# Attention, top-six autocorrelation and two gated feed-forward layers on 1024 rows

A Trainium2 kernel in raw Bass, and a series of changes to it. Each change is traced through the code, then its result is given.

The kernel runs attention over 1024 rows of width 512, and then takes the rows in four chunks of two 128-row blocks through a feed-forward layer, an autocorrelation that weights six lags, and a second feed-forward layer. PE multiplies fp16 or bf16 pieces of fp32 values into PSUM; ACT and DVE take the results out and, with Pool, normalise them and split them into pieces again, and SP moves and transposes data by DMA. Most SBUF buffers printed here are `room(...)` views of one `arena` at fixed KiB offsets, so buffers of different phases share addresses. Each engine runs its own program, and semaphores order them: a `Chain` for dependent DVE instructions, counts such as `nat_ready` and `prodp_ready` between engines, and `tr_done`, `tables_loaded` and others for DMAs. The tables `ROWS_AT` to `BACK_AT` place the autocorrelation stages among the feed-forward blocks, and `banks_free` makes each stage wait until the results of the stage before it have left PSUM banks 2 and 3.

## The inputs

The reference program's inputs, by name, type and shape:

~~~text
L0_attn_x: float32 [1, 1024, 512]
L0_attn_Wq: float32 [512, 512]
L0_attn_Wkv: float32 [512, 256]
L0_attn_Wo: float32 [512, 512]
L0_attn_bo: float32 [512]
L0_ffn_gate_t: int32 [1792, 512]
L0_ffn_up_t: int32 [1792, 512]
L0_ffn_down_t: int32 [512, 1792]
L0_ffn_gate_s: float32 [1792]
L0_ffn_up_s: float32 [1792]
L0_ffn_down_s: float32 [512]
L1_ffn_gate_w: float32 [1376, 512]
L1_ffn_up_w: float32 [1376, 512]
L1_ffn_down_w: float32 [512, 1376]
L1_ffn_gate_a: float32 [16, 512]
L1_ffn_gate_b: float32 [1376, 16]
L1_ffn_up_a: float32 [16, 512]
L1_ffn_up_b: float32 [1376, 16]
L1_ffn_down_a: float32 [16, 1376]
L1_ffn_down_b: float32 [512, 16]
~~~

## The kernel

This version passes the check below. Parts that the changes do not touch are left out, as marked.

~~~python
from contextlib import ExitStack
import concourse.bass as bass
from concourse import mybir
P = 128
T, D = 1024, 512
NT, ND = T // P, D // P
H, G, HD = 32, 8, 16
REP = H // G
TERMS = ((0, 0), (0, 1), (1, 0), (1, 1), (0, 2), (2, 0))
QROWS = HD * len(TERMS)
MROWS = 3
RING = 3
LEAD = 6
UNITS = REP * (NT // 2) * 3
NEG = -1.0e30
LN_EPS = 1.0e-5
FF0, FF1, RANK = 1792, 1376, 16
N0, N1 = FF0 // P, -(-FF1 // P)
TAIL = FF1 - (N1 - 1) * P
FF1P = N1 * P
LAGS = D // 2 + 1
TOPK = 6
SENT = -3.0e38
PICKED = 3.0e38
NCH, SUB = 4, 2
CH = T // NCH
FORWARD = ((0, 0), (0, 1), (1, 2), (1, 3), (2, 0), (2, 1), (3, 2), (3, 3))
BACK = (((0, 0), (2, D // 2), 0), ((1, D), (3, D + D // 2), D // 2))
F32, F16, BF16, I32 = mybir.dt.float32, mybir.dt.float16, mybir.dt.bfloat16, mybir.dt.int32
ALU = mybir.AluOpType
ACT = mybir.ActivationFunctionType
def row_tile(pos):
    return NT - 1 - (pos - LEAD) % NT
def unit(pos, h, c):
    before = sum(REP * len(chunks(row_tile(i))) for i in range(pos))
    return before + len(chunks(row_tile(pos))) * h + c
def chunks(qt):
    if qt < NT // 2:
        return [(0, (qt + 1) * P, True)]
    return [(0, D, False), (D, (qt + 1) * P, True)]
EARLY_UNITS = REP * len(chunks(row_tile(0)))
AHEAD_UNITS = UNITS + unit(LEAD, 0, 0)
class Chain:
    def __init__(self, engine, sem, base=0):
        self.engine, self.sem, self.n = engine, sem, base
    def later(self, instruction):
        self.n = self.n + 1
        instruction.then_inc(self.sem, 1)
    def settle(self):
        self.engine.wait_ge(self.sem, self.n)
    def __call__(self, instruction):
        self.later(instruction)
        self.settle()
def build(nc, x_in, Wq, Wkv, Wo, bo, gate_t, up_t, down_t, gate_s, up_s, down_s,
          gate_w, up_w, down_w, gate_a, gate_b, up_a, up_b, down_a, down_b, dft, power, inverse, out):
    with ExitStack() as ctx:
        def sb(name, shape, dt=F32):
            return ctx.enter_context(nc.sbuf_tensor(name, shape, dt))
        def sem(name):
            return ctx.enter_context(nc.semaphore(name))
        def dram(name, shape, dt=F32):
            return nc.dram_tensor(name, shape, dt, kind="Internal").ap()
        ARENA = 202.5
        arena = sb("arena", [P, int(ARENA * 256)])
        def room(kib, shape, dt=F32):
            n = 1
            for k in shape:
                n *= k
            words = -(-n * (4 if dt in (F32, I32) else 2) // 4)
            start = int(kib * 256)
            assert start + words <= ARENA * 256
            v = arena[:, start:start + words]
            v = v if dt == F32 else v.bitcast(dt)
            names = "abcd"[:len(shape)]
            if len(shape) > 1:
                v = v.rearrange("p (" + " ".join(names) + ") -> p " + " ".join(names),
                                **{names[i]: shape[i] for i in range(len(shape))})
            return v
# ... lines 79 to 96 left out
        wq = room(80, [ND, D])
        wkv = room(88, [ND, 2 * G * HD])
        wk = room(92, [ND, P])
        xnt = room(96, [ND, T])
        xn = room(152, [NT, D])
        prep_p = [room(at, [2, D]) for at in (28, 32, 128, 132)]
        prep_n = [room(at, [4, D], F16) for at in (192, 198, 112, 116)]
        row_late = room(172, [D])
        prep_pw = room(188.25, [FF1])
        prep_dp = room(193.625, [FF1])
        prep_dn = room(117.5, [2, FF1P], F16)
        dft_sb = room(16, [2, len(FORWARD), P], F16)
        pow_sb = room(20, [2, ND, LAGS], F16)
        inv_sb = [room(24.25, [2 * D], F16), room(199, [2 * D], F16)]
        picked = room(26.25, [D + 2])
        spec = [room(28.5, [ND, CH]), room(32.5, [ND, CH])]
        w1d = room(37, [2, N1, D], F16)
        w1g = room(80, [2, ND, FF1], F16)
        w1u = room(101.5, [2, ND, FF1], F16)
        xt = room(123, [NCH, 2, ND, CH], F16)
        y = room(139, [SUB, D])
        u_sb = room(143, [2, CH])
        sg = room(145, [2, CH])
        hs = room(147, [2, CH])
        hid = room(149, [2, 2, CH], F16)
        top = room(151, [SUB, 8])
        wspec = room(152, [ND, CH])
        wback = room(152, [SUB, D])
        sqp = room(156, [2, 2, ND, CH], F16)
        wt = room(164, [2, ND, CH], F16)
        sq = room(168, [2, 2, CH])
        corr = room(172, [SUB, D + 2])
        expc = room(176.25, [SUB, D])
        nat = room(180.25, [2, SUB, 2, D], F16)
        mx = sb("mx", [P, REP, NT])
        mx2 = sb("mx2", [P, REP, NT // 2])
# ... lines 133 to 150 left out
        ps = ctx.enter_context(nc.psum_tensor("ps", [P, 8, 512], F32))
        def s_bank(g, u):
            if isinstance(g, int) and EARLY_UNITS <= UNITS * g + u < AHEAD_UNITS:
                return ps[:, (UNITS * g + u) % 4, :]
            return ps[:, u % 2, :]
# ... lines 156 to 177 left out
        def rsqrt(link, n):
            v, r = var[:, 0:n], rstd[:, 0:n]
            link(nc.vector.tensor_scalar(r.bitcast(I32), v.bitcast(I32), -0.5, float(0x5F3759DF), ALU.mult, ALU.add))
            for _ in range(3):
                link(nc.vector.tensor_tensor(nw[:, 0, 0:n], r, r, ALU.mult))
                link(nc.vector.scalar_tensor_tensor(out=nw[:, 1, 0:n], in0=nw[:, 0, 0:n], scalar=-0.5, in1=v,
                                                    op0=ALU.mult, op1=ALU.mult))
                link(nc.vector.scalar_tensor_tensor(out=r, in0=nw[:, 1, 0:n], scalar=1.5, in1=r,
                                                    op0=ALU.add, op1=ALU.mult))
        XS, WS, TS = 2.0 ** 10, 2.0 ** 8, 2.0 ** 10
        EXPONENT = 0x7F800000
# ... lines 189 to 242 left out
        NB = 2 * N1 + ND
        A_AT = (0, D, 2 * D)
        NA = 2 * D + FF1
# ... lines 246 to 249 left out
        lora_bs = room(56.5, [NB, P], BF16)
        lora_bt = room(63, [NB, P], BF16)
        lora_b = room(69.5, [NB, RANK])
        lora_bres = room(71.25, [NB, RANK])
        lora_out = room(176, [4, D])
        lora_w = room(152, [4, D])
        lora_jobs = [(m, n, 0) for m in range(2) for n in range(N1)] + [(2, n, j) for n in range(ND) for j in range(4)]
        TILES = NCH * (N0 + N1)
        FIRST1 = NCH * N0
        ROWS_AT = (26, 46, 66, 77)
        CORR_AT = (28, 49, 68, 78)
        LAGS_AT = (33, 56, 69, 81)
        SPEC_AT = (40, 61, 73, 85)
        PROD_AT = (45, 63, 75, 87)
        BACK_AT = (48, 65, 76, 88)
        def place(n):
            if n < FIRST1:
                return 0, n // N0, n % N0
            return 1, (n - FIRST1) // N1, (n - FIRST1) % N1
        def rows_of(n):
            layer, _, ht = place(n)
            return TAIL if layer and ht == N1 - 1 else P
        def is_last(n):
            layer, _, ht = place(n)
            return ht == (N0, N1)[layer] - 1
        def order_of(n):
            layer, c, _ = place(n)
            return NCH * layer + c
        def y_bank(k, i):
            return (6, 4)[k % 2] + i
        def height(m, n):
            return TAIL if m < 2 and n == N1 - 1 else P
        def sp_early(sp):
            sp.dma_start(sc0[:, 0, :], gate_s.rearrange("(n p) -> p n", p=P), allow_slow_non_contiguous=True).then_inc(scales0_loaded, 16)
            sp.dma_start(sc0[:, 1, :], up_s.rearrange("(n p) -> p n", p=P), allow_slow_non_contiguous=True).then_inc(scales0_loaded, 16)
            sp.dma_start(row_b[:, :], bo.rearrange("(a d) -> a d", a=1).broadcast_to([P, D])).then_inc(rows_loaded, 16)
        def sp_tables(sp):
            sp.dma_start(dft_sb, dft.rearrange("i (c p) n -> p i c n", p=P)).then_inc(tables_loaded, 16)
            sp.dma_start(pow_sb, power.rearrange("i (c p) n -> p i c n", p=P)).then_inc(tables_loaded, 16)
        def sp_lora(sp):
            full = (N1 - 1) * P
            for m, b in enumerate((gate_b, up_b)):
                sp.dma_start(lora_b[:, m * N1:(m + 1) * N1 - 1, :], b[0:full, :].rearrange("(n p) r -> p n r", p=P)).then_inc(lora_in, 16)
                sp.dma_start(lora_b[0:TAIL, (m + 1) * N1 - 1, :], b[full:FF1, :]).then_inc(lora_in, 16)
            sp.dma_start(lora_b[:, 2 * N1:NB, :], down_b.rearrange("(n p) r -> p n r", p=P)).then_inc(lora_in, 16)
            for at, a in zip(A_AT, (gate_a, up_a, down_a)):
                sp.dma_start(lora_a[0:RANK, at:at + a.shape[1]], a).then_inc(lora_in, 16)
        def sp_lora_stack(sp):
            sp.wait_ge(lora_split, 1)
            sp.dma_start_transpose(lora_bt[:, :, :], lora_bs.rearrange("p n c -> p (n c)")).then_inc(lora_stacked, 16)
            for t, (_, piece) in enumerate(TERMS):
                sp.dma_start(lora_at[RANK * t:RANK * (t + 1), :], lora_ap[0:RANK, piece, :]).then_inc(lora_stacked, 16)
        def lora_tile(w, m, n, j):
            if m < 2:
                return w[m][n * P:n * P + height(m, n), :]
            return w[2][n * P:(n + 1) * P, j * (FF1 // 4):(j + 1) * (FF1 // 4)]
        def sp_weights0(sp, i):
            sp.wait_ge(w0_cast[i], 16)
            sp.dma_start_transpose((w0g, w0u, w0d)[i], w16_d[i]).then_inc(w0_loaded[i], 16)
        def p_of(ht):
            return ht % 4 if ht < 10 else 0
        def p_loads(ht):
            return sum(p_of(k) == p_of(ht) for k in range(ht + 1))
        def hidden_load(sp, ht):
            h, b = height(0, ht), p_of(ht)
            sp.dma_start(prep_p[b][0:h, :, :], lora_d[:, ht * P:ht * P + h, :].rearrange("m p d -> p m d")).then_inc(prep_loaded[b], 16)
        def hidden_store(sp, ht, then_load=None):
            h = height(0, ht)
            sp.wait_ge(prep_done, 2 * (ht + 1))
            sp.dma_start(w1n_d[:, ht * P:ht * P + h, :].rearrange("i p d -> p i d"), prep_n[ht % 4][0:h, :, :]).then_inc(prep_stored[ht % 4], 16)
            if then_load:
                hidden_load(sp, then_load)
        def down_load(sp, o):
            sp.dma_start(prep_dp, lorad_d[o * P:(o + 1) * P, :]).then_inc(pd_loaded, 16)
        def down_store(sp, o):
            sp.wait_ge(pd_done, o + 1)
            sp.dma_start(w1dn_d[:, o * P:(o + 1) * P, :].rearrange("i p n -> p i n"), prep_dn).then_inc(pd_stored, 16)
            if o + 1 < ND:
                down_load(sp, o + 1)
        USES = [("attn", 0), ("attn", 1), ("attn", 2), ("ffn", 0), ("attn", 3), ("lags", 0), ("ffn", 1), ("rolled", 0),
                ("lags", 1), ("ffn", 2), ("rolled", 1), ("lags", 2), ("ffn", 3), ("rolled", 2), ("lags", 3), ("rolled", 3)]
        def use_of(kind, c):
            return USES.index((kind, c))
        def transposes(sp, kind, c):
            use = use_of(kind, c)
            dst = wt if kind == "lags" else xt[:, c]
            for i in range(SUB):
                sp.wait_ge(nat_ready, SUB * use + i + 1)
                sp.dma_start_transpose(dst.rearrange("p i c n -> p (i c) n")[:, :, i * P:(i + 1) * P],
                                       nat[:, use % 2, i, :, :].rearrange("p i d -> p (i d)")).then_inc(tr_done[use], 16)
        def w1_transpose(sp, dst, i, loaded):
            sp.dma_start_transpose(dst, w1n_d[i]).then_inc(w1_loaded[loaded], 16)
        def w1d_transposes(sp, n0, n1, loaded):
            for piece in range(2):
                sp.dma_start_transpose(w1d[:, piece, n0:n1, :], w1dn_d[piece, :, n0 * P:n1 * P]).then_inc(w1_loaded[loaded], 16)
        def sp_rest(sp):
# ... lines 346 to 350 left out
            sp.wait_ge(o_free, SUB * 3)
            sp.dma_start(row_b[:, :], down_s.rearrange("(a d) -> a d", a=1).broadcast_to([P, D])).then_inc(rows_loaded, 16)
            hidden_store(sp, 8, 10)
            hidden_store(sp, 9)
            hidden_store(sp, 10)
            sp.wait_ge(exps_ready, 1)
            sp.dma_start(pw_d.rearrange("(n p) -> p n", p=P), pw1[:, :], allow_slow_non_contiguous=True).then_inc(pw_stored, 16)
            for b in range(4):
                sp.wait_ge(prep_stored[b], 16 * len(range(b, N1, 4)))
            sp.dma_start(inv_sb[0], inverse[0]).then_inc(tables_loaded, 16)
            down_load(sp, 0)
            sp.dma_start(inv_sb[1], inverse[1]).then_inc(inverse_loaded, 16)
            sp.wait_ge(pw_stored, 16)
            sp.dma_start(prep_pw[:, :], pw_d[0:FF1].rearrange("(a n) -> a n", a=1).broadcast_to([P, FF1])).then_inc(pw_loaded, 16)
            w1_transpose(sp, w1g[:, 0], 0, 0)
            transposes(sp, "ffn", 0)
            w1_transpose(sp, w1g[:, 1], 1, 0)
            transposes(sp, "attn", 3)
            down_store(sp, 0)
            w1_transpose(sp, w1u[:, 0], 2, 1)
            down_store(sp, 1)
            transposes(sp, "lags", 0)
            transposes(sp, "ffn", 1)
            down_store(sp, 2)
# ... lines 375 to 381 left out
            w1d_transposes(sp, 0, W1D_CUT, 2)
            transposes(sp, "lags", 1)
            w1d_transposes(sp, W1D_CUT, N1, 3)
            transposes(sp, "ffn", 2)
# ... lines 386 to 391 left out
            transposes(sp, "rolled", 2)
            transposes(sp, "lags", 3)
            out_store(sp, 0)
            transposes(sp, "rolled", 3)
# ... lines 396 to 399 left out
        def out_store(sp, c):
            sp.wait_ge(x_done, c + 1)
            sp.dma_start(out[0].rearrange("(t p) d -> p t d", p=P)[:, SUB * c:SUB * (c + 1), :],
                         x[:, SUB * c:SUB * (c + 1), :]).then_inc(out_done, 16)
        def moments(link):
            link.settle()
            for i in range(SUB):
                link.later(nc.vector.bn_aggr(mv[:, i, :], stats[:, i, :]))
            link.settle()
            link(nc.vector.tensor_scalar(var[:, 0:SUB], mv[:, 0:SUB, 1], LN_EPS, None, ALU.add))
            rsqrt(link, SUB)
        def normalised(link, of, to):
            for i in range(SUB):
                link.later(nc.vector.tensor_scalar(to[:, i, :], of[:, i, :], mv[:, i, 0:1], rstd[:, i:i + 1],
                                                   ALU.subtract, ALU.mult))
            link.settle()
        def shifted(link, c, to, first=False):
            was = shift[:, SUB * c:SUB * (c + 1)]
            link(nc.vector.scalar_tensor_tensor(out=was if first else moved[:, :], in0=mv[:, 0:SUB, 0], scalar=-1.0, in1=rstd[:, 0:SUB],
                                                op0=ALU.mult, op1=ALU.mult))
            if not first:
                link(nc.vector.tensor_tensor(to, was, moved[:, :], ALU.add))
        def row_stats(link, of):
            for i in range(SUB):
                link.later(nc.vector.bn_stats(stats[:, i, :], of[:, i, :]))
        def added(link, c, first=False):
            for i in range(SUB):
                xi = x[:, SUB * c + i, :]
                link.later(nc.vector.scalar_tensor_tensor(out=xi, in0=y[:, i, :], scalar=rstd[:, i:i + 1], in1=xi,
                                                          op0=ALU.mult, op1=ALU.add))
            shifted(link, c, shift[:, SUB * c:SUB * (c + 1)], first)
            row_stats(link, x[:, SUB * c:SUB * (c + 1), :])
            moments(link)
            link(nc.vector.tensor_scalar(rstd[:, 0:SUB], rstd[:, 0:SUB], XS, None, ALU.mult))
        def normalised_rows(link, c, to):
            normalised(link, x[:, SUB * c:SUB * (c + 1), :], to)
        def after_attention(dve, link, c):
            for i in range(SUB):
                n = SUB * c + i
                dve.wait_ge(o_ready, n + 1)
                bias = row_b[:, :] if c < 3 else row_late
                nc.vector.tensor_tensor(y[:, i, :], ps[:, OUT_BANK[c] + i, :], bias, ALU.add).then_inc(o_free, 1)
                dve.wait_ge(o_free, n + 1)
                link.later(nc.vector.bn_stats(stats[:, i, :], y[:, i, :]))
            moments(link)
            added(link, c, True)
            normalised_rows(link, c, y)
            pieces(dve, link, use_of("attn", c))
        def scaled_rows(dve, link, k):
            for i in range(SUB):
                n = SUB * k + i
                dve.wait_ge(y_ready, n + 1)
                nc.vector.tensor_tensor(y[:, i, :], ps[:, y_bank(k, i), :], row_b[:, :], ALU.mult).then_inc(y_free, 1)
                dve.wait_ge(y_free, n + 1)
                link.later(nc.vector.bn_stats(stats[:, i, :], y[:, i, :]))
        def ffn_added(dve, link, c):
            dve.wait_ge(rows_loaded, 32)
            scaled_rows(dve, link, c)
            moments(link)
            added(link, c)
        def ffn_pieces(dve, link, c):
            normalised_rows(link, c, expc)
            fold(link, expc)
            pieces(dve, link, use_of("ffn", c))
        def after_ffn(dve, link, c):
            ffn_added(dve, link, c)
            ffn_pieces(dve, link, c)
        def rolled(dve, link, c):
            unfold(dve, link, c)
            row_stats(link, y)
            moments(link)
            added(link, c)
            normalised_rows(link, c, y)
            pieces(dve, link, use_of("rolled", c))
        def last_norm(dve, link, c):
            dve.wait_ge(drow_loaded, 16)
            scaled_rows(dve, link, NCH + c)
            moments(link)
            shifted(link, c, moved[:, :])
            for i in range(SUB):
                link.later(nc.vector.tensor_scalar(y[:, i, :], y[:, i, :], rstd[:, i:i + 1], moved[:, i:i + 1], ALU.mult, ALU.add))
            link.settle()
            xc = x[:, SUB * c:SUB * (c + 1), :]
            nc.vector.tensor_tensor(xc, xc, y, ALU.add).then_inc(x_done, 1)
            dve.wait_ge(x_done, c + 1)
        H2 = D // 2
        def fold(link, of):
            low, top_half = of[:, :, 0:H2], of[:, :, H2:D]
            link.later(nc.vector.tensor_tensor(y[:, :, 0:H2], low, top_half, ALU.add))
            link(nc.vector.tensor_tensor(y[:, :, H2:D], low, top_half, ALU.subtract))
        def unfold(dve, link, c):
            dve.wait_ge(back_taken, SUB * (c + 1))
            even, odd = wback[:, :, 0:H2], wback[:, :, H2:D]
            link.later(nc.vector.tensor_tensor(y[:, :, 0:H2], even, odd, ALU.add))
            nc.vector.tensor_tensor(y[:, :, H2:D], even, odd, ALU.subtract).then_inc(unfolded, 1)
            link.settle()
            dve.wait_ge(unfolded, c + 1)
        def pieces(dve, link, use):
            if use > 1:
                dve.wait_ge(tr_done[use - 2], 16 * SUB)
            for i in range(SUB):
                link.later(nc.vector.tensor_copy(nat[:, use % 2, i, 0, :], y[:, i, :]))
            link.settle()
            for i in range(SUB):
                nc.vector.tensor_tensor(nat[:, use % 2, i, 1, :], y[:, i, :], nat[:, use % 2, i, 0, :], ALU.subtract).then_inc(nat_ready, 1)
            dve.wait_ge(nat_ready, SUB * (use + 1))
        def exponent(link, to, of, least):
            link(nc.vector.tensor_scalar(to.bitcast(I32), of.bitcast(I32), EXPONENT, None, ALU.bitwise_and))
            link(nc.vector.tensor_scalar(to, to, least, None, ALU.max))
        def inverse_of(link, to, of, shift):
            link(nc.vector.tensor_scalar(to.bitcast(I32), of.bitcast(I32), -1.0, float((254 + shift) << 23), ALU.mult, ALU.add))
        def lora_pieces(dve, link):
            dve.wait_ge(lora_in, 16 * 8)
# ... lines 513 to 526 left out
            link.settle()
            nc.vector.tensor_tensor(ap[2], ar, ap[1], ALU.subtract).then_inc(lora_split, 1)
        def scales0(dve, link):
            dve.wait_ge(scales0_loaded, 32)
# ... lines 531 to 541 left out
            for ht in range(N0):
                nc.vector.tensor_scalar(w0d[:, ht, :], w0d[:, ht, :], ex0[:, 0, ht:ht + 1], None, ALU.mult).then_inc(scales0_ready, 1)
        def hidden_tiles(dve, tiles):
            for ht in tiles:
# ... lines 546 to 559 left out
                for m in range(2):
                    nc.vector.scalar_tensor_tensor(out=q[0:h, 2 * m + 1, :], in0=p[:, m, :], scalar=ie1[0:h, m, :],
                                                   in1=q[0:h, 2 * m, :], op0=ALU.mult, op1=ALU.subtract).then_inc(prep_done, 1)
        PREP_LINKS = 6
        def hidden_scales(dve, link):
# ... lines 565 to 568 left out
            link(nc.vector.tensor_tensor(pw1[:, :], e1[:, 0, :], e1[:, 1, :], ALU.mult))
            nc.vector.tensor_scalar(pw1[:, :], pw1[:, :], 32.0, None, ALU.mult).then_inc(exps_ready, 1)
        def prepare_down(dve, link, o):
            v, e, ie, high, low = prep_dp, f1[:, o:o + 1], ie1[:, 0, :], prep_dn[:, 0, 0:FF1], prep_dn[:, 1, 0:FF1]
# ... lines 573 to 582 left out
            link(nc.vector.tensor_scalar(high, v, ie, None, ALU.mult))
            nc.vector.scalar_tensor_tensor(out=low, in0=v, scalar=ie, in1=high, op0=ALU.mult, op1=ALU.subtract).then_inc(pd_done, 1)
            dve.wait_ge(pd_done, o + 1)
            if o == ND - 1:
                nc.vector.tensor_scalar(f1[:, :], f1[:, :], 1.0 / WS, None, ALU.mult).then_inc(f1_ready, 1)
        def peaks(dve, link, c):
            if c == 0:
                link(nc.vector.memset(corr[:, :, D:D + 2], SENT))
            for i in range(SUB):
                k = SUB * c + i
                dve.wait_ge(c_ready, k + 1)
                cr, p = corr[:, i, :], ps[:, 2 + i, :]
                link.later(nc.vector.tensor_scalar(cr[:, 0:LAGS], p[:, 0:LAGS], 2.0 ** -14, None, ALU.mult))
                nc.vector.tensor_scalar(cr[:, LAGS:D], p[:, D - LAGS:0:-1], 2.0 ** -14, None, ALU.mult).then_inc(corr_taken, 1)
                link.settle()
                dve.wait_ge(corr_taken, k + 1)
                link(nc.vector.max(out=top[:, i, :], in_=cr[:, 0:D]))
                link(nc.vector.tensor_scalar(ntop[:, i:i + 1], top[:, i, 0:1], -1.0, None, ALU.mult))
                nc.vector.memset(top[:, i, TOPK:8], SENT).then_inc(top_ready, 1)
            dve.wait_ge(top_ready, SUB * (c + 1))
        def lag_weights(dve, link, c):
            for i in range(SUB):
                k = SUB * c + i
                link(nc.vector.match_replace(out=picked[:, :], in_to_replace=top[:, i, :], in_values=corr[:, i, :], imm_value=PICKED))
                dve.wait_ge(e_ready, k + 1)
                nc.vector.scalar_tensor_tensor(out=expc[:, i, :], in0=picked[:, 0:D], scalar=PICKED, in1=expc[:, i, :],
                                               op0=ALU.is_equal, op1=ALU.mult).then_inc(pick_done, 1)
                dve.wait_ge(pick_done, k + 1)
            fold(link, expc)
            pieces(dve, link, use_of("lags", c))
            r = rsum[:, SUB * c:SUB * (c + 1)]
            link(nc.vector.reciprocal(r, wsum[:, SUB * c:SUB * (c + 1)]))
            nc.vector.tensor_scalar(r, r, 2.0 ** -22, None, ALU.mult).then_inc(sums_ready, 1)
        def spectra(dve, link, c):
            dve.wait_ge(wf_taken, 2 * (c + 1))
            dve.wait_ge(sqp_ready, 2 * (c + 1))
            half = ND // 2
            t = y.rearrange("p i (a n) -> p (i a) n", a=2)
            for j in range(half):
                a, b = spec[c % 2][:, j, :], spec[c % 2][:, half + j, :]
                al, be = wspec[:, j, :], wspec[:, half + j, :]
                link.later(nc.vector.tensor_tensor(t[:, 0, :], a, al, ALU.mult))
                link.later(nc.vector.tensor_tensor(t[:, 1, :], b, be, ALU.mult))
                link.later(nc.vector.tensor_tensor(t[:, 2, :], a, be, ALU.mult))
                link.later(nc.vector.tensor_tensor(t[:, 3, :], b, al, ALU.mult))
                link.settle()
                if j == 0:
                    link.later(nc.vector.scalar_tensor_tensor(out=a, in0=t[:, 1, :], scalar=notdc[:, 0:1], in1=t[:, 0, :],
                                                              op0=ALU.mult, op1=ALU.add))
                    link(nc.vector.tensor_tensor(b, t[:, 2, :], t[:, 3, :], ALU.subtract))
                    nc.vector.tensor_copy(b[0:1, :], t[0:1, 1, :]).then_inc(prod_ready, 1)
                else:
                    link.later(nc.vector.tensor_tensor(a, t[:, 0, :], t[:, 1, :], ALU.add))
                    nc.vector.tensor_tensor(b, t[:, 2, :], t[:, 3, :], ALU.subtract).then_inc(prod_ready, 1)
                    link.settle()
                dve.wait_ge(prod_ready, half * c + j + 1)
# ... lines 639 to 677 left out
        def lora_bank(k):
            return 6 + k % 2 if k < LORA_LATE[0] else 4 + (k - LORA_LATE[0]) % 4
        def lora_load(act, k):
            src = lora_tile((gate_w, up_w, down_w), *lora_jobs[k])
            act.dma_start(lora_w[0:src.shape[0], k % 4, 0:src.shape[1]], src).then_inc(lora_w_loaded[k % 4], 16)
        def lora_store(act, k):
            act.wait_ge(lora_added, k + 1)
            dst = lora_tile((lora_d[0], lora_d[1], lorad_d), *lora_jobs[k])
            act.dma_start(dst, lora_out[0:dst.shape[0], k % 4, 0:dst.shape[1]]).then_inc(lora_stored[k % 4], 16)
            if k + 4 < len(lora_jobs):
                lora_load(act, k + 4)
# ... lines 689 to 697 left out
        LORA_IN = {j: range(4 * (j - 2), 4 * (j - 1)) for j in range(2, 1 + ND)}
        LORA_LATE = range(LORA_IN[ND][-1] + 1, len(lora_jobs))
        def all_lora_stored(engine):
            for k in range(4):
                engine.wait_ge(lora_stored[k], 16 * len(lora_jobs[k::4]))
        def down_read(engine, n):
            if is_last(n):
                engine.wait_ge(y_ready, SUB * (order_of(n) + 1))
            else:
                engine.wait_ge(down_done, n + 1 - order_of(n))
# ... lines 708 to 734 left out
        def act_high(act, n):
            h, b = rows_of(n), n % 2
            act.wait_ge(hs_ready, n + 1)
            if n >= 2:
                down_read(act, n - 2)
            nc.scalar.copy(hid[0:h, 0, b, :], hs[0:h, b, :]).then_inc(hi_ready, 1)
        def halves(bank):
            return ps[:, bank, :].rearrange("p (f n) -> p f n", f=2)
# ... lines 743 to 753 left out
                nc.scalar.copy(sqp[:, c % 2, 0, 2 * j:2 * j + 2, :], sq[:, j]).then_inc(sqh_ready, 1)
        def lag_terms(act, c):
            for i in range(SUB):
                k = SUB * c + i
                act.wait_ge(top_ready, k + 1)
                nc.scalar.activation(etop[:, 0:TOPK], top[:, i, 0:TOPK], ACT.Exp, bias=ntop[:, i:i + 1],
                                     accum_out=wsum[:, k:k + 1]).then_inc(act_chain, 1)
                act.wait_ge(act_chain, k + 1)
                if c:
                    act.wait_ge(nat_ready, SUB * (use_of("lags", c - 1) + 1))
                nc.scalar.activation(expc[:, i, :], corr[:, i, 0:D], ACT.Exp, bias=ntop[:, i:i + 1]).then_inc(e_ready, 1)
        act_chain = sem("act_chain")
        def weight_spectrum_take(act, c):
            if c:
                act.wait_ge(unfolded, c)
            for j in range(2):
                act.wait_ge(wf_ready, 2 * c + j + 1)
                nc.scalar.activation(wspec[:, 2 * j:2 * j + 2, :], halves(2 + j), ACT.Copy, scale=16.0 / TS).then_inc(wf_taken, 1)
        def product_high(act, c):
            act.wait_ge(c_ready, SUB * (c + 1))
            for j in range(2):
                act.wait_ge(prod_ready, 2 * c + j + 1)
                nc.scalar.copy(sqp[:, c % 2, 0, j:ND:2, :], spec[c % 2][:, j:ND:2, :]).then_inc(prodh_ready, 1)
        def back_take(act, c):
            act.wait_ge(sums_ready, c + 1)
            for i in range(SUB):
                k = SUB * c + i
                act.wait_ge(b_ready, k + 1)
                nc.scalar.activation(wback[:, i, :], ps[:, 2 + i, :], ACT.Copy, scale=rsum[:, k:k + 1]).then_inc(back_taken, 1)
        def pool_lora(pool):
            for k, (m, n, j) in enumerate(lora_jobs):
# ... lines 785 to 787 left out
                nc.gpsimd.tensor_tensor(lora_out[0:h, k % 4, 0:w], lora_out[0:h, k % 4, 0:w], lora_w[0:h, k % 4, 0:w],
                                        ALU.add).then_inc(lora_added, 1)
        def pool_rest(pool):
            for n in range(TILES):
# ... lines 792 to 800 left out
        def power_low(pool, c):
            for j in range(2):
                pool.wait_ge(sqh_ready, 2 * c + j + 1)
                nc.gpsimd.tensor_tensor(sqp[:, c % 2, 1, 2 * j:2 * j + 2, :], sq[:, j], sqp[:, c % 2, 0, 2 * j:2 * j + 2, :],
                                        ALU.subtract).then_inc(sqp_ready, 1)
        def product_low(pool, c):
            for j in range(2):
                pool.wait_ge(prodh_ready, 2 * c + j + 1)
                nc.gpsimd.tensor_tensor(sqp[:, c % 2, 1, j:ND:2, :], spec[c % 2][:, j:ND:2, :], sqp[:, c % 2, 0, j:ND:2, :],
                                        ALU.subtract).then_inc(prodp_ready, 1)
        def pool_product(pool, n):
            h, b = rows_of(n), n % 2
# ... lines 813 to 818 left out
        def pool_low(pool, n):
            h, b = rows_of(n), n % 2
            pool.wait_ge(hi_ready, n + 1)
            nc.gpsimd.tensor_tensor(hid[0:h, 1, b, :], hs[0:h, b, :], hid[0:h, 0, b, :], ALU.subtract).then_inc(hid_ready, 1)
        TWO = ((0, 0), (0, 1))
        THREE = ((0, 0), (0, 1), (1, 0))
# ... lines 825 to 833 left out
        OUT_BANK = (4, 6, 4, 2)
# ... lines 835 to 838 left out
            def out_rows(c, i, chunks_of_ctx):
                for kt in chunks_of_ctx:
                    last = nc.tensor.matmul(ps[:, OUT_BANK[c] + i, :], ctxt[:, kt, (SUB * c + i) * P:(SUB * c + i + 1) * P], wo[:, kt, :],
                                            start=kt == 0, stop=kt == ND - 1)
                return last
# ... lines 844 to 875 left out
        STAGES = sorted([(at[c], s, c) for s, at in enumerate((ROWS_AT, CORR_AT, SPEC_AT, BACK_AT)) for c in range(NCH)])
        def banks_free(pe, stage, c):
            at = [(s, k) for _, s, k in STAGES].index((stage, c))
            if at == 0:
                pe.wait_ge(o_free, SUB * 4)
            else:
                _, before, k = STAGES[at - 1]
                pe.wait_ge((sq_ready, corr_taken, wf_taken, back_taken)[before], 2 * (k + 1))
        def folded(ft):
            return [(n, kt) for n, (f, kt) in enumerate(FORWARD) if f == ft]
        def forward(pe, x_of, ready):
            for ft in range(ND):
                product(pe, ps[:, 2 + ft // 2, CH * (ft % 2):CH * (ft % 2 + 1)], lambda w, k: dft_sb[:, w, k[0], :],
                        lambda r, k: x_of[:, r, k[1], :], ready if ft % 2 else None, folded(ft))
        def rows_spectrum(pe, c):
            pe.wait_ge(tables_loaded, 48)
            pe.wait_ge(tr_done[use_of("ffn", c)], 16 * SUB)
            banks_free(pe, 0, c)
            forward(pe, xt[:, c], f_ready)
        def correlate(pe, c):
            pe.wait_ge(sqp_ready, 2 * (c + 1))
            banks_free(pe, 1, c)
            for i in range(SUB):
                product(pe, ps[:, 2 + i, 0:LAGS], lambda w, kt: sqp[:, c % 2, w, kt, i * P:(i + 1) * P],
                        lambda r, kt: pow_sb[:, r, kt, :], c_ready)
        def weight_spectra(pe, c):
            pe.wait_ge(tr_done[use_of("lags", c)], 16 * SUB)
            banks_free(pe, 2, c)
            forward(pe, wt, wf_ready)
        def back(pe, c):
            pe.wait_ge(inverse_loaded, 16)
            pe.wait_ge(prodp_ready, 2 * (c + 1))
            banks_free(pe, 3, c)
            for i in range(SUB):
                for *parts, to in BACK:
                    product(pe, ps[:, 2 + i, to:to + D // 2], lambda w, k: sqp[:, c % 2, w, k[0], i * P:(i + 1) * P],
                            lambda r, k: inv_sb[r][:, k[1]:k[1] + D // 2], b_ready if to else None, parts)
        def product(pe, to, lhs, rhs, ready, parts=range(ND)):
            for kt in parts:
                for w, r in THREE:
                    last = nc.tensor.matmul(to, lhs(w, kt), rhs(r, kt), start=(kt, w, r) == (parts[0], 0, 0),
                                            stop=(kt, w, r) == (parts[-1], 1, 0))
            if ready:
                last.then_inc(ready, 1)
        def pe_hidden(pe, n):
            layer, c, ht = place(n)
            h, b = rows_of(n), n % 2
            if ht == 0:
                pe.wait_ge(tr_done[use_of(("attn", "rolled")[layer], c)], 16 * SUB)
            if n == FIRST1:
                pe.wait_ge(w1_loaded[0], 32)
# ... lines 927 to 931 left out
            for o in range(2):
                w = ((lambda p: w0g, lambda p: w0u), (lambda p: w1g[:, p], lambda p: w1u[:, p]))[layer][o]
                for kt in range(ND):
                    for t in terms:
# ... lines 936 to 962 left out
        def for_groups(eng, body):
            body(eng, 0, 0)
            with eng.Fori(1, G - 2) as g:
                body(eng, g, 1)
            body(eng, G - 2, G - 2)
            body(eng, G - 1, G - 1)
        HOPS = (("den", 0), ("den", 1), ("max", 0), ("den", 2), ("max", 1), ("den", 3), ("max", 2))
        RECIPROCAL_STEP, NORM_STEP, OUT_STEP = 2, 4, (0, 1)
        def load_q(sp, g):
            for s, (qp, _) in enumerate(TERMS):
                src = qp_d[qp].rearrange("(g h d) t -> g d h t", g=G, h=REP)
                sp.dma_start(qt6[HD * s:HD * (s + 1), g % RING, :, :], src[g]).then_inc(qt_loaded, 16)
# ... lines 975 to 987 left out
        def den_hop(sp, g, hop):
# ... lines 989 to 997 left out
            else:
                sp.wait_ge(rec_stored, 16 * (g + 1))
                for h in range(REP):
                    sp.dma_start(recb[32 * h:32 * h + 32, :], rec_d[g, h:h + 1, :].broadcast_to([32, T])).then_inc(rec_loaded, 16)
        def ctx_store(sp, g, upper, stored=None):
            sp.wait_ge(ctx_ready, g + 1)
            for h in range(REP):
                at = REP * HD * upper + HD * h
                sp.dma_start(ctxt[at:at + HD, g - ND * upper, :], ctxn[32 * h:32 * h + HD, :]).then_inc(stored or ctx_stored, 16)
        def sp_group(sp, g, shape, upper=0, w0=None):
            if shape < G - 2:
                if shape > 0:
# ... lines 1010 to 1034 left out
        def normalise(pool, g):
            pool.wait_ge(rec_loaded, 16 * REP * (g + 1))
            if not isinstance(g, int) or g > 0:
                pool.wait_ge(ctx_stored, 16 * REP * g)
            nc.gpsimd.tensor_tensor(ctxn[:, :], osb[:, :], recb[:, :], ALU.mult).then_inc(ctx_ready, 1)
# ... lines 1040 to 1052 left out
        def row_max(dve, g, pos, first):
            qt = row_tile(pos)
            for h in range(REP):
                for c, (k0, k1, diagonal) in enumerate(chunks(qt)):
# ... lines 1057 to 1059 left out
                    if diagonal:
# ... lines 1061 to 1066 left out
                        nc.vector.tensor_tensor_reduce(
                            out=junk[:, h, 0:w], in0=s_bank(g, u)[:, 0:w], in1=strip[:, D - w:D], scale=1.0, scalar=3.0 * NEG,
                            op0=ALU.add, op1=ALU.max, accum_out=to).then_inc(s_taken, 1)
                    else:
                        nc.vector.reduce_max(mx[:, h, qt:qt + 1], s_bank(g, u)[:, 0:w],
                                             mybir.AxisListType.X).then_inc(s_taken, 1)
        def max_pieces(dve, g):
# ... lines 1074 to 1083 left out
            n(nc.vector.tensor_copy(p3[:, 1], mr[:, :, :]))
            nc.vector.tensor_tensor(p3[:, 2], mr[:, :, :], p3[:, 1], ALU.subtract).then_inc(m3_ready, 1)
            dve.wait_ge(m3_ready, g + 1)
        max_chain = sem("max_chain")
        def ahead(g, kt, shape):
            n = NT + kt + LEAD
            if shape + n // NT >= G:
                return None
            return g + n // NT, n % NT
        def reciprocals(dve, g):
            dve.wait_ge(den_loaded, 16 * (g + 1))
            if not isinstance(g, int) or g > 0:
                dve.wait_ge(rec_stored, 16 * g)
            nc.vector.reciprocal(recs[:, :], dens[:, :]).then_inc(rec_ready, 1)
# ... lines 1098 to 1106 left out
        def take_o(act, g):
            act.wait_ge(pv_done, NT * (g + 1))
            if not isinstance(g, int) or g > 0:
                act.wait_ge(ctx_ready, g)
            nc.scalar.copy(osb[:, :], o_flat).then_inc(o_taken, 1)
# ... lines 1112 to 1147 left out
        def row_ranges(kt):
            return [(max(q, kt * P), q + 2 * P) for q in range(T - 2 * P, kt * P - 2 * P, -2 * P)]
# ... lines 1150 to 1182 left out
        SUM_SLOTS = ((2,), (3, 4, 6, 7), (3, 4, 6, 7), (3, 5, 7), (1, 2, 3), (2, 3), (2, 3), (2,))
# ... lines 1184 to 1260 left out
        def _(dve):
# ... lines 1262 to 1277 left out
            for t in range(NT):
                nc.vector.tensor_scalar(xn[:, t, :], x[:, t, :], mv[:, t, 0:1], rstd[:, t:t + 1],
                                        ALU.subtract, ALU.mult).then_inc(xn_ready, 1)
            lora_pieces(dve, link)
            for j in range(1 + ND):
# ... lines 1283 to 1287 left out
                nc.vector.tensor_tensor(res[:, b, :], ps[:, 2 + 2 * b:4 + 2 * b, :].rearrange("p b n -> p (b n)"), pc[0][:, b, :],
                                        ALU.subtract).then_inc(res_ready, 1)
                dve.wait_ge(res_ready, j + 1)
                link(nc.vector.tensor_copy(pc[1][:, b, :], res[:, b, :]))
                nc.vector.tensor_tensor(pc[2][:, b, :], res[:, b, :], pc[1][:, b, :], ALU.subtract).then_inc(pieces_ready, 1)
            for pos in range(1, NT):
                row_max(dve, 0, pos, True)
# ... lines 1295 to 1363 left out
            def early_scores():
                g, *rest = early.pop(0)
                scores(pe, g, *rest, g == 0)
# ... lines 1367 to 1382 left out
                def between(i):
                    if j in LORA_IN and i < len(LORA_IN[j]):
                        lora_job(pe, LORA_IN[j][i], *lora_jobs[LORA_IN[j][i]])
                    if j == ND:
                        early_scores()
# ... lines 1388 to 1405 left out
    def angle(a, b):
        return 2 * np.pi * (np.outer(a, b) % D) / D
    def in_pieces(a):
        high = a.astype(np.float16)
        return np.stack([high, (a - high).astype(np.float16)])
# ... lines 1411 to 1424 left out
_INS = ["L0_attn_x", "L0_attn_Wq", "L0_attn_Wkv", "L0_attn_Wo", "L0_attn_bo",
# ... lines 1426 to 1428 left out
_OUTS = [((1, T, D), "float32")]
def kernel(**inputs):
# ... lines 1431 to 1436 left out
    def give(name, a):
        arrays[name] = a
        args.append(nc.dram_tensor(name, a.shape, _mybir.dt.from_np(a.dtype), kind="ExternalInput").ap())
# ... lines 1440 to 1443 left out
    for i, (shape, dtype) in enumerate(_OUTS):
        args.append(nc.dram_tensor(f"out_{i}_dram", shape, _mybir.dt.from_np(_np.dtype(dtype)), kind="ExternalOutput").ap())
# ... lines 1446 to 1449 left out
~~~

## The check

Each version is built for the chip and then run in the instruction-level simulator with its race detector on. The run must end, and the outputs must be finite and agree with the reference within bounds. A version can fail by a data race (a PSUM bank conflict among them), a semaphore race, a deadlock, NaN or inf, wrong values, a read of memory that it has not written, or a refusal by the build. The simulator fills memory that was never written with NaN and refuses most reads of bytes that still belong to an earlier tile.

## Change 1, to the kernel above

~~~diff
--- before.py
+++ after.py
@@ -760,7 +760,7 @@
                                      accum_out=wsum[:, k:k + 1]).then_inc(act_chain, 1)
                 act.wait_ge(act_chain, k + 1)
                 if c:
-                    act.wait_ge(nat_ready, SUB * (use_of("lags", c - 1) + 1))
+                    act.wait_ge(pick_done, k - 1)
                 nc.scalar.activation(expc[:, i, :], corr[:, i, 0:D], ACT.Exp, bias=ntop[:, i:i + 1]).then_inc(e_ready, 1)
         act_chain = sem("act_chain")
         def weight_spectrum_take(act, c):
@@ -903,7 +903,6 @@
             banks_free(pe, 2, c)
             forward(pe, wt, wf_ready)
         def back(pe, c):
-            pe.wait_ge(inverse_loaded, 16)
             pe.wait_ge(prodp_ready, 2 * (c + 1))
             banks_free(pe, 3, c)
             for i in range(SUB):
~~~

The change makes `lag_terms` wait on `pick_done` at `k - 1` instead of on `nat_ready` before it writes `expc`, and removes the `inverse_loaded` wait from `back`. Two things are to be checked: whether every DVE read of the previous chunk's `expc`, `fold` included, is finished before ACT rewrites it, and whether both halves of `inv_sb` are ordered before the matmuls of `back`.

With `k = SUB * c + i`, `pick_done` at `k - 1` marks the pick that rewrote `expc[:, i, :]` for chunk c-1. `fold(link, expc)` reads after both picks, so that count alone leaves it open. `act.wait_ge(top_ready, k + 1)` closes it. `corr` and `top` hold one chunk, so DVE runs `lag_weights` of chunk c-1, which reads them, before `peaks` of chunk c, which rewrites them and raises `top_ready`. The last instruction of `fold` goes through `link(...)`, which settles, so its reads end before `peaks` starts.

`inv_sb[0]` is the third DMA on `tables_loaded`, and `rows_spectrum` waits for all 48. `inv_sb[1]` goes out on SP over 128 rows, hence 16 engines, ahead of `transposes(sp, "ffn", 0)`, which also has 128 rows on both sides. By the Trainium skill, "DMA: Bandwidth & Descriptors", an engine's increment lands after every earlier write from that engine. `rows_spectrum` for chunk 0 waits for all 32 increments of those transposes, and `back` uses products of that spectrum, so both halves are loaded.

Verdict: it passes the check.

Result: the version passed the check.

## Change 2, on top of change 1

~~~diff
--- before.py
+++ after.py
@@ -103,11 +103,12 @@
         prep_n = [room(at, [4, D], F16) for at in (192, 198, 112, 116)]
         row_late = room(172, [D])
         prep_pw = room(188.25, [FF1])
-        prep_dp = room(193.625, [FF1])
+        prep_dp = room(112, [FF1])
         prep_dn = room(117.5, [2, FF1P], F16)
         dft_sb = room(16, [2, len(FORWARD), P], F16)
         pow_sb = room(20, [2, ND, LAGS], F16)
-        inv_sb = [room(24.25, [2 * D], F16), room(199, [2 * D], F16)]
+        inv_sb = room(194, [2, 2 * D], F16)
+        high = room(24.25, [SUB, D // 2])
         picked = room(26.25, [D + 2])
         spec = [room(28.5, [ND, CH]), room(32.5, [ND, CH])]
         w1d = room(37, [2, N1, D], F16)
@@ -256,12 +257,12 @@
         lora_jobs = [(m, n, 0) for m in range(2) for n in range(N1)] + [(2, n, j) for n in range(ND) for j in range(4)]
         TILES = NCH * (N0 + N1)
         FIRST1 = NCH * N0
-        ROWS_AT = (26, 46, 66, 77)
-        CORR_AT = (28, 49, 68, 78)
+        ROWS_AT = (26, 46, 65, 77)
+        CORR_AT = (28, 49, 67, 78)
         LAGS_AT = (33, 56, 69, 81)
         SPEC_AT = (40, 61, 73, 85)
-        PROD_AT = (45, 63, 75, 87)
-        BACK_AT = (48, 65, 76, 88)
+        PROD_AT = (46, 64, 76, 87)
+        BACK_AT = (48, 65, 77, 88)
         def place(n):
             if n < FIRST1:
                 return 0, n // N0, n % N0
@@ -357,9 +358,8 @@
             sp.dma_start(pw_d.rearrange("(n p) -> p n", p=P), pw1[:, :], allow_slow_non_contiguous=True).then_inc(pw_stored, 16)
             for b in range(4):
                 sp.wait_ge(prep_stored[b], 16 * len(range(b, N1, 4)))
-            sp.dma_start(inv_sb[0], inverse[0]).then_inc(tables_loaded, 16)
             down_load(sp, 0)
-            sp.dma_start(inv_sb[1], inverse[1]).then_inc(inverse_loaded, 16)
+            sp.dma_start(inv_sb, inverse.rearrange("i p n -> p i n")).then_inc(inverse_loaded, 16)
             sp.wait_ge(pw_stored, 16)
             sp.dma_start(prep_pw[:, :], pw_d[0:FF1].rearrange("(a n) -> a n", a=1).broadcast_to([P, FF1])).then_inc(pw_loaded, 16)
             w1_transpose(sp, w1g[:, 0], 0, 0)
@@ -408,9 +408,9 @@
             link.settle()
             link(nc.vector.tensor_scalar(var[:, 0:SUB], mv[:, 0:SUB, 1], LN_EPS, None, ALU.add))
             rsqrt(link, SUB)
-        def normalised(link, of, to):
-            for i in range(SUB):
-                link.later(nc.vector.tensor_scalar(to[:, i, :], of[:, i, :], mv[:, i, 0:1], rstd[:, i:i + 1],
+        def normalised(link, of):
+            for i in range(SUB):
+                link.later(nc.vector.tensor_scalar(y[:, i, :], of[:, i, :], mv[:, i, 0:1], rstd[:, i:i + 1],
                                                    ALU.subtract, ALU.mult))
             link.settle()
         def shifted(link, c, to, first=False):
@@ -431,8 +431,8 @@
             row_stats(link, x[:, SUB * c:SUB * (c + 1), :])
             moments(link)
             link(nc.vector.tensor_scalar(rstd[:, 0:SUB], rstd[:, 0:SUB], XS, None, ALU.mult))
-        def normalised_rows(link, c, to):
-            normalised(link, x[:, SUB * c:SUB * (c + 1), :], to)
+        def normalised_rows(link, c):
+            normalised(link, x[:, SUB * c:SUB * (c + 1), :])
         def after_attention(dve, link, c):
             for i in range(SUB):
                 n = SUB * c + i
@@ -443,7 +443,7 @@
                 link.later(nc.vector.bn_stats(stats[:, i, :], y[:, i, :]))
             moments(link)
             added(link, c, True)
-            normalised_rows(link, c, y)
+            normalised_rows(link, c)
             pieces(dve, link, use_of("attn", c))
         def scaled_rows(dve, link, k):
             for i in range(SUB):
@@ -458,8 +458,8 @@
             moments(link)
             added(link, c)
         def ffn_pieces(dve, link, c):
-            normalised_rows(link, c, expc)
-            fold(link, expc)
+            normalised_rows(link, c)
+            fold(link)
             pieces(dve, link, use_of("ffn", c))
         def after_ffn(dve, link, c):
             ffn_added(dve, link, c)
@@ -469,7 +469,7 @@
             row_stats(link, y)
             moments(link)
             added(link, c)
-            normalised_rows(link, c, y)
+            normalised_rows(link, c)
             pieces(dve, link, use_of("rolled", c))
         def last_norm(dve, link, c):
             dve.wait_ge(drow_loaded, 16)
@@ -483,10 +483,11 @@
             nc.vector.tensor_tensor(xc, xc, y, ALU.add).then_inc(x_done, 1)
             dve.wait_ge(x_done, c + 1)
         H2 = D // 2
-        def fold(link, of):
-            low, top_half = of[:, :, 0:H2], of[:, :, H2:D]
-            link.later(nc.vector.tensor_tensor(y[:, :, 0:H2], low, top_half, ALU.add))
-            link(nc.vector.tensor_tensor(y[:, :, H2:D], low, top_half, ALU.subtract))
+        def fold(link):
+            low, top_half = y[:, :, 0:H2], y[:, :, H2:D]
+            link(nc.vector.tensor_copy(high, top_half))
+            link(nc.vector.tensor_tensor(top_half, low, high, ALU.subtract))
+            link(nc.vector.tensor_tensor(low, low, high, ALU.add))
         def unfold(dve, link, c):
             dve.wait_ge(back_taken, SUB * (c + 1))
             even, odd = wback[:, :, 0:H2], wback[:, :, H2:D]
@@ -605,10 +606,10 @@
                 k = SUB * c + i
                 link(nc.vector.match_replace(out=picked[:, :], in_to_replace=top[:, i, :], in_values=corr[:, i, :], imm_value=PICKED))
                 dve.wait_ge(e_ready, k + 1)
-                nc.vector.scalar_tensor_tensor(out=expc[:, i, :], in0=picked[:, 0:D], scalar=PICKED, in1=expc[:, i, :],
+                nc.vector.scalar_tensor_tensor(out=y[:, i, :], in0=picked[:, 0:D], scalar=PICKED, in1=expc[:, i, :],
                                                op0=ALU.is_equal, op1=ALU.mult).then_inc(pick_done, 1)
                 dve.wait_ge(pick_done, k + 1)
-            fold(link, expc)
+            fold(link)
             pieces(dve, link, use_of("lags", c))
             r = rsum[:, SUB * c:SUB * (c + 1)]
             link(nc.vector.reciprocal(r, wsum[:, SUB * c:SUB * (c + 1)]))
@@ -903,12 +904,13 @@
             banks_free(pe, 2, c)
             forward(pe, wt, wf_ready)
         def back(pe, c):
+            pe.wait_ge(inverse_loaded, 16)
             pe.wait_ge(prodp_ready, 2 * (c + 1))
             banks_free(pe, 3, c)
             for i in range(SUB):
                 for *parts, to in BACK:
                     product(pe, ps[:, 2 + i, to:to + D // 2], lambda w, k: sqp[:, c % 2, w, k[0], i * P:(i + 1) * P],
-                            lambda r, k: inv_sb[r][:, k[1]:k[1] + D // 2], b_ready if to else None, parts)
+                            lambda r, k: inv_sb[:, r, k[1]:k[1] + D // 2], b_ready if to else None, parts)
         def product(pe, to, lhs, rhs, ready, parts=range(ND)):
             for kt in parts:
                 for w, r in THREE:
~~~

The change moves `prep_dp` and `inv_sb`, loads `inv_sb` in one DMA counted on `inverse_loaded`, folds `y` in place through `high`, and shifts some stage positions. Two things are to be checked: whether the increments of `tables_loaded` reach the 48 that `rows_spectrum` waits for, and whether `prep_dp` at its new address is disjoint from `w1u[:, 0]` while both are in use.

`sp_tables` issues two DMAs on `tables_loaded`, 32 in all, and the third now counts on `inverse_loaded`. `rows_spectrum` still waits for 48, so PE parks there. That is one fault, but a deadlock shows only when every engine has stopped, and SP goes on: its next waits are `pw_stored` at 16, `nat_ready` up to 10, for uses 3 and 4, and `pd_done` at 1, none of which takes a result of `rows_spectrum`.

`prep_dp` is 1376 fp32 words from 112 KiB, up to 117.375. `w1u` starts at 101.5, and one piece is 4 x 1376 fp16, 10.75 KiB, so `w1u[:, 0]` ends at 112.25. They share 0.25 KiB.

`down_store(sp, 0)` waits for `pd_done` at 1 and ends with `down_load(sp, 1)`, which writes `prep_dp`. The next line, `w1_transpose(sp, w1u[:, 0], 2, 1)`, waits for nothing. The Trainium skill, "DMA: Bandwidth & Descriptors", gives data descriptors on one queue no barrier, so two unordered DMAs write the same bytes: a data race.

Verdict: it fails with a data race.

Result: the version failed with a data race.

~~~text
RaceCondition: Single-core race (core 0)
WRITE(arena) without proper synchronization with prior op WRITE(arena) that updates pd_loaded to 32, but this WRITE only waited on pd_loaded >= 16. Both are SDMA packets (numbered per (queue, engine) ring, over the whole run, in the order their producers registered them): prior is packets on HWDGE queue of SP (qSPDynamicHW) engines 0,1,2,3,4,5,6,7,8,9,10,11,12,13,14,15 (#251 on engine 0); current is packets on HWDGE queue of SP (qSPDynamicHW) engines 0,1,2,3,4,5,6,7,8,9,10,11,12,13,14,15 (#252 on engine 0): the two DMAs spray these bytes over their engines differently (or the simulator does no [cut]
[cut]
~~~

## Change 3, on top of change 1

This one passes the check and is taken as given; later changes start from it.

~~~diff
--- before.py
+++ after.py
@@ -108,6 +108,7 @@
         dft_sb = room(16, [2, len(FORWARD), P], F16)
         pow_sb = room(20, [2, ND, LAGS], F16)
         inv_sb = [room(24.25, [2 * D], F16), room(199, [2 * D], F16)]
+        high = room(26.25, [SUB, D // 2])
         picked = room(26.25, [D + 2])
         spec = [room(28.5, [ND, CH]), room(32.5, [ND, CH])]
         w1d = room(37, [2, N1, D], F16)
@@ -408,9 +409,9 @@
             link.settle()
             link(nc.vector.tensor_scalar(var[:, 0:SUB], mv[:, 0:SUB, 1], LN_EPS, None, ALU.add))
             rsqrt(link, SUB)
-        def normalised(link, of, to):
-            for i in range(SUB):
-                link.later(nc.vector.tensor_scalar(to[:, i, :], of[:, i, :], mv[:, i, 0:1], rstd[:, i:i + 1],
+        def normalised(link, of):
+            for i in range(SUB):
+                link.later(nc.vector.tensor_scalar(y[:, i, :], of[:, i, :], mv[:, i, 0:1], rstd[:, i:i + 1],
                                                    ALU.subtract, ALU.mult))
             link.settle()
         def shifted(link, c, to, first=False):
@@ -431,8 +432,8 @@
             row_stats(link, x[:, SUB * c:SUB * (c + 1), :])
             moments(link)
             link(nc.vector.tensor_scalar(rstd[:, 0:SUB], rstd[:, 0:SUB], XS, None, ALU.mult))
-        def normalised_rows(link, c, to):
-            normalised(link, x[:, SUB * c:SUB * (c + 1), :], to)
+        def normalised_rows(link, c):
+            normalised(link, x[:, SUB * c:SUB * (c + 1), :])
         def after_attention(dve, link, c):
             for i in range(SUB):
                 n = SUB * c + i
@@ -443,7 +444,7 @@
                 link.later(nc.vector.bn_stats(stats[:, i, :], y[:, i, :]))
             moments(link)
             added(link, c, True)
-            normalised_rows(link, c, y)
+            normalised_rows(link, c)
             pieces(dve, link, use_of("attn", c))
         def scaled_rows(dve, link, k):
             for i in range(SUB):
@@ -458,8 +459,8 @@
             moments(link)
             added(link, c)
         def ffn_pieces(dve, link, c):
-            normalised_rows(link, c, expc)
-            fold(link, expc)
+            normalised_rows(link, c)
+            fold(link)
             pieces(dve, link, use_of("ffn", c))
         def after_ffn(dve, link, c):
             ffn_added(dve, link, c)
@@ -469,7 +470,7 @@
             row_stats(link, y)
             moments(link)
             added(link, c)
-            normalised_rows(link, c, y)
+            normalised_rows(link, c)
             pieces(dve, link, use_of("rolled", c))
         def last_norm(dve, link, c):
             dve.wait_ge(drow_loaded, 16)
@@ -483,10 +484,11 @@
             nc.vector.tensor_tensor(xc, xc, y, ALU.add).then_inc(x_done, 1)
             dve.wait_ge(x_done, c + 1)
         H2 = D // 2
-        def fold(link, of):
-            low, top_half = of[:, :, 0:H2], of[:, :, H2:D]
-            link.later(nc.vector.tensor_tensor(y[:, :, 0:H2], low, top_half, ALU.add))
-            link(nc.vector.tensor_tensor(y[:, :, H2:D], low, top_half, ALU.subtract))
+        def fold(link):
+            low, top_half = y[:, :, 0:H2], y[:, :, H2:D]
+            link(nc.vector.tensor_copy(high, top_half))
+            link(nc.vector.tensor_tensor(top_half, low, high, ALU.subtract))
+            link(nc.vector.tensor_tensor(low, low, high, ALU.add))
         def unfold(dve, link, c):
             dve.wait_ge(back_taken, SUB * (c + 1))
             even, odd = wback[:, :, 0:H2], wback[:, :, H2:D]
@@ -605,10 +607,10 @@
                 k = SUB * c + i
                 link(nc.vector.match_replace(out=picked[:, :], in_to_replace=top[:, i, :], in_values=corr[:, i, :], imm_value=PICKED))
                 dve.wait_ge(e_ready, k + 1)
-                nc.vector.scalar_tensor_tensor(out=expc[:, i, :], in0=picked[:, 0:D], scalar=PICKED, in1=expc[:, i, :],
+                nc.vector.scalar_tensor_tensor(out=y[:, i, :], in0=picked[:, 0:D], scalar=PICKED, in1=expc[:, i, :],
                                                op0=ALU.is_equal, op1=ALU.mult).then_inc(pick_done, 1)
                 dve.wait_ge(pick_done, k + 1)
-            fold(link, expc)
+            fold(link)
             pieces(dve, link, use_of("lags", c))
             r = rsum[:, SUB * c:SUB * (c + 1)]
             link(nc.vector.reciprocal(r, wsum[:, SUB * c:SUB * (c + 1)]))
@@ -888,7 +890,7 @@
                 product(pe, ps[:, 2 + ft // 2, CH * (ft % 2):CH * (ft % 2 + 1)], lambda w, k: dft_sb[:, w, k[0], :],
                         lambda r, k: x_of[:, r, k[1], :], ready if ft % 2 else None, folded(ft))
         def rows_spectrum(pe, c):
-            pe.wait_ge(tables_loaded, 48)
+            pe.wait_ge(tables_loaded, 32)
             pe.wait_ge(tr_done[use_of("ffn", c)], 16 * SUB)
             banks_free(pe, 0, c)
             forward(pe, xt[:, c], f_ready)
@@ -903,6 +905,7 @@
             banks_free(pe, 2, c)
             forward(pe, wt, wf_ready)
         def back(pe, c):
+            pe.wait_ge(inverse_loaded, 16)
             pe.wait_ge(prodp_ready, 2 * (c + 1))
             banks_free(pe, 3, c)
             for i in range(SUB):
~~~

## Change 4, on top of change 3

~~~diff
--- before.py
+++ after.py
@@ -358,7 +358,6 @@
             sp.dma_start(pw_d.rearrange("(n p) -> p n", p=P), pw1[:, :], allow_slow_non_contiguous=True).then_inc(pw_stored, 16)
             for b in range(4):
                 sp.wait_ge(prep_stored[b], 16 * len(range(b, N1, 4)))
-            sp.dma_start(inv_sb[0], inverse[0]).then_inc(tables_loaded, 16)
             down_load(sp, 0)
             sp.dma_start(inv_sb[1], inverse[1]).then_inc(inverse_loaded, 16)
             sp.wait_ge(pw_stored, 16)
@@ -890,7 +889,7 @@
                 product(pe, ps[:, 2 + ft // 2, CH * (ft % 2):CH * (ft % 2 + 1)], lambda w, k: dft_sb[:, w, k[0], :],
                         lambda r, k: x_of[:, r, k[1], :], ready if ft % 2 else None, folded(ft))
         def rows_spectrum(pe, c):
-            pe.wait_ge(tables_loaded, 32)
+            pe.wait_ge(tables_loaded, 48)
             pe.wait_ge(tr_done[use_of("ffn", c)], 16 * SUB)
             banks_free(pe, 0, c)
             forward(pe, xt[:, c], f_ready)
~~~

The change removes the DMA that loads `inv_sb[0]` and raises the `tables_loaded` wait in `rows_spectrum` from 32 to 48. Two things are to be checked: whether the DMAs that remain bring `tables_loaded` to 48, and whether `inv_sb[0]` holds the first piece of `inverse` when `back` reads it.

`sp_tables` issues two DMAs on `tables_loaded`, for `dft_sb` and `pow_sb`, each adding 16. The deleted line was the third, so the count ends at 32. `rows_spectrum` now begins with `pe.wait_ge(tables_loaded, 48)`, and PE parks there for chunk 0.

No engine can free it. With PE parked, `forward` and then `correlate` never run, so `c_ready` stays at 0. DVE's `peaks` for chunk 0 waits for `c_ready` at 1, and ACT's `lag_terms` waits for the `top_ready` that `peaks` would raise. `lag_weights` is not reached, so the pieces of use 5 are never made. `transposes(sp, "lags", 0)` needs `nat_ready` at 11, while uses 0 to 4 give 10, so SP cannot pass that line.

`inv_sb[0]` is a second fault: the deleted DMA was the one that filled it, yet `back` still multiplies by `inv_sb[r]` with r at 0. PE meets the first fault earlier, since `back` needs products of the spectrum that `rows_spectrum` makes. The program deadlocks.

Verdict: it deadlocks.

Result: the version deadlocked.

~~~text
DeadlockException: Deadlock detected!
simulate(): machine quiescent with 15 timeline(s) still parked — deadlock:
  The program has branches, so an instruction said to be still to come may never run.
  Core 0: PE is stuck at I-8323 (EventSemaphore, just before kernel.py:917): tables_loaded (Sem218) is 32 and must be >= 48. Everything found on this core that adds to it has run; SP
~~~

## Change 5, on top of change 3

~~~diff
--- before.py
+++ after.py
@@ -890,7 +890,7 @@
                 product(pe, ps[:, 2 + ft // 2, CH * (ft % 2):CH * (ft % 2 + 1)], lambda w, k: dft_sb[:, w, k[0], :],
                         lambda r, k: x_of[:, r, k[1], :], ready if ft % 2 else None, folded(ft))
         def rows_spectrum(pe, c):
-            pe.wait_ge(tables_loaded, 32)
+            pe.wait_ge(tables_loaded, 48)
             pe.wait_ge(tr_done[use_of("ffn", c)], 16 * SUB)
             banks_free(pe, 0, c)
             forward(pe, xt[:, c], f_ready)
~~~

The change raises the `tables_loaded` wait in `rows_spectrum` from 32 to 48. Two things are to be checked: whether the third increment of `tables_loaded` comes from a DMA that SP can issue without PE first passing `rows_spectrum`, and whether this wait together with `inverse_loaded` orders the loads of both halves of `inv_sb` before `back`.

`tables_loaded` gets 16 from each of three DMAs: `dft_sb` and `pow_sb` in `sp_tables`, and `inv_sb[0]` in `sp_rest`, 48 in all. The third stands on SP ahead of `transposes(sp, "ffn", 0)`. `rows_spectrum` for chunk 0 already waits for `tr_done` of those transposes at 32, so PE could never pass before SP had issued the `inv_sb[0]` load. A DMA that has been issued waits on no semaphore, so its 16 increments arrive whatever PE does. The larger count adds no dependency that could close a circle.

A wait for 48 is the full count of all three DMAs, so no part of `dft_sb`, `pow_sb` or `inv_sb[0]` can still be missing when it passes. `inv_sb[1]` is alone on `inverse_loaded`, and `back` waits for its full 16. `back` for any chunk also waits for `prodp_ready`, which counts pieces of products built from a spectrum that `rows_spectrum` made, so PE has passed the 48 by then. Both halves of `inv_sb` are in place before the first matmul reads them.

Verdict: it passes the check.

Result: the version passed the check.
